# A change to a kernel

A Trainium2 kernel in raw Bass for eight cores. Each change is traced through the code before it is run; then its result is given, and at the end why.

## The inputs

From the reference program:

~~~python
kernel_name = 'mk_prb_d1_jaxref_2048_850e49'
def setup_inputs(seed: int = 0):
    np.random.seed(seed)
    _w = jnp.asarray
    def _L0_attn_setup():
        import jax, jax.numpy as jnp
        import numpy as np
        EMBED_DIM = 2048
        NUM_HEADS = 16
        HEAD_DIM = EMBED_DIM // NUM_HEADS
        KV_C = 512
        Q_C = 1536
        B, S = (2, 2048)
        SCALE = 1.0 / np.sqrt(HEAD_DIM)
        key = jax.random.key(seed)
        ks = jax.random.split(key, 6)
        init = lambda k, shape: jax.random.normal(k, shape, dtype=jnp.float32) / np.sqrt(shape[1])
        return {'x': jax.random.normal(ks[0], (B, S, EMBED_DIM), dtype=jnp.float32), 'w_dq': init(ks[1], (Q_C, EMBED_DIM)), 'w_uq': init(ks[2], (NUM_HEADS * HEAD_DIM, Q_C)), 'w_dkv': init(ks[3], (KV_C, EMBED_DIM)), 'w_ukv': init(ks[4], (2 * NUM_HEADS * HEAD_DIM, KV_C)), 'w_out': init(ks[5], (EMBED_DIM, EMBED_DIM))}
    _L0_attn_in = _L0_attn_setup()
    def _L0_ffn_setup():
        import jax, jax.numpy as jnp
        import numpy as np
        EPS = 1e-05
        def _weight_quant(w):
            scale = jnp.clip(jnp.mean(jnp.abs(w)), EPS, None)
            wq = jnp.clip(jnp.round(w / scale), -1.0, 1.0) * scale
            return w + jax.lax.stop_gradient(wq - w)
        def _act_quant(x):
            scale = 127.0 / jnp.clip(jnp.max(jnp.abs(x), axis=-1, keepdims=True), EPS, None)
            xq = jnp.clip(jnp.round(x * scale), -128.0, 127.0) / scale
            return x + jax.lax.stop_gradient(xq - x)
        def _bitlinear(x, w):
            return jnp.einsum('...i,oi->...o', _act_quant(x), _weight_quant(w))
        key = jax.random.key(seed)
        k1, k2, k3, k4 = jax.random.split(key, 4)
        d_model, d_ffn = (2048, 8192)
        B, S = (4, 2048)
        x = jax.random.normal(k1, (B, S, d_model), dtype=jnp.float32)
        w_gate = jax.random.normal(k2, (d_ffn, d_model), dtype=jnp.float32) * d_model ** (-0.5)
        w_up = jax.random.normal(k3, (d_ffn, d_model), dtype=jnp.float32) * d_model ** (-0.5)
        w_down = jax.random.normal(k4, (d_model, d_ffn), dtype=jnp.float32) * d_ffn ** (-0.5)
        return {'x': x, 'w_gate': w_gate, 'w_up': w_up, 'w_down': w_down}
    _L0_ffn_in = _L0_ffn_setup()
    _d = {
        "L0_attn_x": _L0_attn_in["x"],
        "L0_attn_w_dq": _L0_attn_in["w_dq"],
        "L0_attn_w_uq": _L0_attn_in["w_uq"],
        "L0_attn_w_dkv": _L0_attn_in["w_dkv"],
        "L0_attn_w_ukv": _L0_attn_in["w_ukv"],
        "L0_attn_w_out": _L0_attn_in["w_out"],
        "L0_ffn_w_gate": _L0_ffn_in["w_gate"],
        "L0_ffn_w_up": _L0_ffn_in["w_up"],
        "L0_ffn_w_down": _L0_ffn_in["w_down"],
    }
    _x0 = _d["L0_attn_x"]
    _d["L0_attn_x"] = jax.random.normal(jax.random.fold_in(jax.random.key(seed), 1), (2, 4096, 2048), dtype=_x0.dtype)
    del _x0
    return _d
~~~

## The kernel

This version passes the check below. Parts that the changes do not touch are left out, as marked.

~~~python
import math
import contextlib
import numpy as np
import ml_dtypes
import concourse.bass as bass
import concourse.mybir as mybir
from concourse.bass_utils import run_bass_kernel_spmd
F32 = mybir.dt.float32
BF16 = mybir.dt.bfloat16
F16 = mybir.dt.float16
I32 = mybir.dt.int32
I16 = mybir.dt.int16
AF = mybir.ActivationFunctionType
ALU = mybir.AluOpType
AX = mybir.AxisListType.X
NCORES = 8
D = 2048
FD = 16
QCD = 12
KVCD = 4
HN = 16
FF = 8192
FH = FF // 128
NK = 4608
# ... lines 25 to 39 stand in the diff
    xo_d = nc.dram_tensor("xo", [NQ, D], F32, kind="ExternalInput").ap()
    wdq_d = nc.dram_tensor("wdqT", [D, 1536], F32, kind="ExternalInput").ap()
    wuq_d = nc.dram_tensor("wuqT", [1536, D], F32, kind="ExternalInput").ap()
    wdkv_d = nc.dram_tensor("wdkvT", [D, 512], F32, kind="ExternalInput").ap()
    wukv_d = nc.dram_tensor("wukvT", [512, 2 * D], F32, kind="ExternalInput").ap()
    wo_d = nc.dram_tensor("wot", [FD, 128, D], F32, kind="ExternalInput").ap()
    wg_d = nc.dram_tensor("wgt", [FH, 128, D], F32, kind="ExternalInput").ap()
# ... lines 47 to 56 stand in the diff
    xqs_d = nc.dram_tensor("xqs", [FD, 128, NQ], BF16).ap()
    def at(name, shape, dt, kb):
# ... lines 59 to 65 stand in the diff
            ("sums_c", [128, 48], F32), ("sumsq_c", [128, 48], F32), ("lnt0", [128, 48], F32),
            ("lnt1", [128, 48], F32), ("lnt2", [128, 48], F32), ("scq", [128, 8], F32),
            ("xnmax", [128, 8], F32), ("acc3", [128, 4], F32), ("thr", [128, 16], F32),
# ... lines 69 to 77 left out
    scq, xnmax, acc3, thr = small["scq"], small["xnmax"], small["acc3"], small["thr"]
    sgs, hmax, dscl, hlow = small["sgs"], small["hmax"], small["dscl"], small["hlow"]
    vec, identf, auxs, cpool = small["vec"], small["identf"], small["auxs"], small["cpool"]
    onesf, cids = small["onesf"], small["cids"]
# ... lines 82 to 84 left out
    ckv = at("ckv", [128, KVCD, NK], BF16, 8)
    wukv = at("wukv", [128, KVCD, 2 * D], BF16, 44)
    qfm = at("qfm", [128, HN, NQ], BF16, 76)
    otall = at("otall", [128, HN, NQ], BF16, 108)
# ... lines 89 to 94 left out
    xts = (xt0, xt1)
# ... lines 96 to 99 left out
    qu_h = at("qu_h", [128, D], F16, 172)
    qu_g = at("qu_g", [128, D], F32, 180)
# ... lines 102 to 112 stand in the diff
    sgrow = at("sgrow", [128, NQ], F32, 72)
    gs = at("gs", [128, 2, NQ], F32, 76)
# ... lines 115 to 144 stand in the diff
    def sem(name):
        return stack.enter_context(nc.semaphore(name))
    bar = sem("bar")
    c_in, c_set = sem("c_in"), sem("c_set")
    x_in = (sem("x_in0"), sem("x_in1"))
    w_in = (sem("w_in0"), sem("w_in1"))
    p_in = (sem("p_in0"), sem("p_in1"))
    p_v, p_s = sem("p_v"), sem("p_s")
    wdkv_c = sem("wdkv_c")
    ln_sq, ln_sum, ln_v, ln_var = sem("ln_sq"), sem("ln_sum"), sem("ln_v"), sem("ln_var")
    ln_ln, ln_rstd, ln_nb, xn_rdy = sem("ln_ln"), sem("ln_rstd"), sem("ln_nb"), sem("xn_rdy")
    tp_mm, tp_ev = sem("tp_mm"), sem("tp_ev")
    dkv_mm, dkv_ev = sem("dkv_mm"), sem("dkv_ev")
    xq_m, xq_sc, xq_u, xq_h, xq_v = sem("xq_m"), sem("xq_sc"), sem("xq_u"), sem("xq_h"), sem("xq_v")
# ... lines 159 to 166 stand in the diff
                                               sem("sg_mm"), sem("sg_row"))
    gw_in, uw_in = (sem("gw_in0"), sem("gw_in1")), (sem("uw_in0"), sem("uw_in1"))
    gt_s, ut_s, tg_v, tu_v = sem("gt_s"), sem("ut_s"), sem("tg_v"), sem("tu_v")
# ... lines 170 to 173 left out
    hx_t, hx_v, dg_v, row_mm, row_v = sem("hx_t"), sem("hx_v"), sem("dg_v"), sem("row_mm"), sem("row_v")
# ... lines 175 to 177 left out
    xo_in, ao_in = (sem("xo_in0"), sem("xo_in1")), (sem("ao_in0"), sem("ao_in1"))
    y_o = tuple(sem("y_o%d" % i) for i in range(4))
    def barrier(e, k):
# ... lines 181 to 188 stand in the diff
        return hqi[0][:, n, :] if n < 48 else hqi[1][:, n - 48, :]
# ... lines 190 to 200 stand in the diff
            if h2 == 1:
                e.wait_ge(wdkv_c, 1)
# ... lines 203 to 213 left out
        for n in range(8):
            cc, h2 = divmod(n, 2)
# ... lines 216 to 220 left out
        for n in range(QCD + FD):
            src, nch, col = (wdq_d, FD, n) if n < QCD else (wuq_d, QCD, n - QCD)
            if n >= 2:
                e.wait_ge(wst_c, n - 1)
# ... lines 225 to 240 stand in the diff
                e.wait_ge(hs_o[n], 256)
                e.wait_ge(hm_v, 2 * FH)
# ... lines 243 to 278 left out
        for oc in range(4, FD):
# ... lines 280 to 284 left out
    def pool_prog(e):
# ... lines 286 to 307 left out
        for k in range(32):
            if k >= 2:
                e.wait_ge(p_s, 20 + k - 1)
# ... lines 311 to 321 stand in the diff
            e.wait_ge(h_v, n + 1)
            e.dma_start(out=hs_d[n], in_=hst[:, n % 4, :]).then_inc(hs_o[n % 4], 16)
        for oc in range(FD):
# ... lines 325 to 329 left out
        for oc in range(FD):
# ... lines 331 to 334 left out
    def act_prog(e):
        def ln_tile(it, own):
# ... lines 337 to 353 left out
            a = e.activation(out=xntb[:, it % 2, :], in_=buf[:], func=AF.Identity, scale=lnt1[:, c], bias=lnt2[:, c])
            if own:
# ... lines 356 to 362 stand in the diff
        for it in range(NQT):
            ln_tile(NKC + it, True)
            e.wait_ge(xq_sc, it + 1)
            e.activation(out=qu_u[:], in_=xnof[:, it % 2, :], func=AF.Identity, scale=scq[:, it:it + 1],
                         bias=F16B).then_inc(xq_u, 1)
# ... lines 368 to 372 left out
        for qc in range(QCD):
            e.wait_ge(p_in[0], 16 * (26 + qc + 1))
            e.activation(out=pd0[:], in_=pd0[:], func=AF.Abs, accum_out=acc_col(44 + qc)).then_inc(p_s, 1)
# ... lines 376 to 396 stand in the diff
                e.activation(out=twi[:, st % 3, 0, :], in_=gst[:, st % 2, :], func=AF.Identity, scale=thr[:, 0:1]
                             ).then_inc(gt_s, 1)
                e.wait_ge(uw_in[st % 2], 16 * (st // 2 + 1))
# ... lines 400 to 420 left out
        for m in range(16, FH):
            if m >= 22:
# ... lines 423 to 434 stand in the diff
        def ln_small(it):
            c = slice(it, it + 1)
# ... lines 437 to 448 left out
        def abs_sum(buf, slot, ready, k):
            e.wait_ge(p_in[slot], ready)
            e.reduce_sum(out=acc_col(k), in_=buf[:], axis=AX, apply_absolute_value=True).then_inc(p_v, 1)
# ... lines 452 to 496 left out
        for n in range(QCD + FD):
# ... lines 498 to 503 left out
            for half in range(2):
                e.wait_ge(qp_mm, 2 * n + half + 1)
                dst = qcfm[:, n, half * 512:(half + 1) * 512] if n < QCD else \
# ... lines 507 to 523 stand in the diff
            e.tensor_scalar(out=thr[:, 6:7], in0=auxs[:, 8:9], scalar1=1.0 / 127.0, scalar2=None, op0=ALU.mult
                            ).then_inc(sc_v, 1)
            e.tensor_scalar(out=thr[:, 8:9], in0=auxs[:, 9:10], scalar1=1.0 / 127.0, scalar2=None, op0=ALU.mult
# ... lines 527 to 532 left out
            e.tensor_scalar(out=sgs[:], in0=xnmax[:], scalar1=thr[:, 6:7], scalar2=None, op0=ALU.mult
                            ).then_inc(sc_v, 1)
            e.wait_ge(sc_v, 11)
            e.reciprocal(out=hlow[:], in_=hlow[:]).then_inc(sc_v, 1)
# ... lines 537 to 588 stand in the diff
                n = st - 2
# ... lines 590 to 603 stand in the diff
                    e.tensor_copy(out=hmx[:], in_=hst[:, 0, :]).then_inc(hm_v, 1)
                    e.tensor_copy(out=hmn[:], in_=hst[:, 0, :]).then_inc(hm_v, 1)
# ... lines 606 to 610 left out
        e.scalar_tensor_tensor(out=hmx[:], in0=hmn[:], scalar=-1.0, in1=hmx[:], op0=ALU.mult, op1=ALU.max
                               ).then_inc(hm_v, 1)
        def ao_evac(oc):
# ... lines 614 to 620 stand in the diff
                e.wait_ge(ao_o[0], 128)
                e.wait_ge(ao_o[1], 128)
            e.tensor_tensor(out=hqint(n), in0=hst[:, n % 4, :], in1=qrow[:], op=ALU.mult).then_inc(hq_v, 1)
# ... lines 624 to 626 left out
        def clip2(m):
# ... lines 628 to 634 stand in the diff
        e.tensor_scalar(out=vec[:, 1, :], in0=vec[:, 0, :], scalar1=1.0 / 127.0, scalar2=None, op0=ALU.mult
                        ).then_inc(hx_v, 1)
        e.tensor_tensor(out=vec[:, 3, :], in0=vec[:, 0, :], in1=xnmax[:], op=ALU.mult).then_inc(hx_v, 1)
        e.wait_ge(hx_v, 4)
        e.reciprocal(out=vec[:, 2, :], in_=vec[:, 1, :]).then_inc(hx_v, 1)
# ... lines 640 to 642 left out
        for t in range(8):
            e.tensor_scalar(out=dgh[:, t, :], in0=identf[:], scalar1=vec[:, 2, t:t + 1], scalar2=None,
                            op0=ALU.mult).then_inc(dg_v, 1)
        for t in range(8):
            e.tensor_scalar(out=dgd[:, t, :], in0=identf[:], scalar1=vec[:, 3, t:t + 1], scalar2=None,
# ... lines 648 to 655 stand in the diff
                ao_evac(oc)
# ... lines 657 to 683 left out
        for oc in range(4):
# ... lines 685 to 693 left out
        for oc in range(4, FD):
# ... lines 695 to 698 left out
    def pe_prog(e):
        def transposes(src, base):
            for fc in range(FD):
                if base + fc >= 4:
# ... lines 703 to 709 stand in the diff
            e.wait_ge(xn_rdy, it + 1)
            transposes(xntb[:, it % 2, :], 16 * it)
            if sl == 3:
                e.wait_ge(tp_ev, 16 * (it + 1))
                for cc in range(KVCD):
                    if gi >= 1:
                        e.wait_ge(dkv_ev, 4 * (gi - 1) + cc + 1)
                    for fc in range(FD):
                        mm = e.matmul(out=banks[cc], lhsT=wdkv[:, fc, cc * 128:(cc + 1) * 128],
# ... lines 719 to 729 left out
        for n in range(QCD + FD):
# ... lines 731 to 734 left out
            for half in range(2):
# ... lines 736 to 738 left out
                src = xnofm if n < QCD else qcfm
                for fc in range(nch):
                    mm = e.matmul(out=banks[i % 4], lhsT=wst_b[:, n % 2, fc, :],
# ... lines 742 to 834 stand in the diff
                                      rhs=xqfm[:, fc, half * 512:(half + 1) * 512],
                                      start=(fc == 0), stop=(fc == FD - 1))
                mm.then_inc((g_mm, u_mm)[gu], 1)
        def out_proj(oc):
            e.wait_ge(wo_in[oc % 6], 16 * (oc // 6 + 1))
            if oc >= 2:
# ... lines 841 to 847 stand in the diff
        e.wait_ge(h_v, FH - 1)
# ... lines 849 to 863 stand in the diff
            out_proj(oc)
        e.wait_ge(ao_v, FD)
        e.wait_ge(row_v, 2)
        for b in range(16):
            e.wait_ge(dq_v, b + 1)
            for hc in range(4 * b, 4 * b + 4):
                e.wait_ge(hq_s, hc + 1)
                for o in range(4):
                    for half in range(2):
                        mm = e.matmul(out=banks[2 * o + half], lhsT=td1[:, b % 2, hc % 4, o, :],
                                      rhs=hq(hc)[:, half * 512:(half + 1) * 512], start=(hc == 0), stop=(hc == FH - 1))
            mm.then_inc(d1_mm, 1)
        for oc in range(4, FD):
# ... lines 877 to 900 left out
            pool_prog(nc.gpsimd)
# ... lines 902 to 913 stand in the diff
def kernel(L0_attn_x, L0_attn_w_dq, L0_attn_w_uq, L0_attn_w_dkv, L0_attn_w_ukv,
# ... lines 915 to 929 left out
    wdt = np.ascontiguousarray(np.concatenate([wd1, wd2], axis=0))
# ... lines 931 to 952 stand in the diff
~~~

## The check

Each version is built for the chip and then run in the instruction-level simulator with its race detector on. The run must end, and the outputs must be finite and agree with the reference within bounds. A version can fail by a data race, a semaphore race, a deadlock, NaN or inf, wrong values, a read of memory that it has not written, or a refusal by the build. The simulator fills memory that was never written with NaN and refuses most reads of bytes that still belong to an earlier tile.

## Change 1, to the kernel above

~~~diff
--- before.py
+++ after.py
@@ -25,15 +25,26 @@
 NKC = 36
 NQ = 1024
 NQT = 8
-HPG = 2
-NGRP = HN // HPG
 SCALE = 1.0 / math.sqrt(128.0)
 F16B = 1536.0
 EPS = 1e-5
 EXPB = -5.0
+MASKED = -30000.0
 KB = 1024
 SB0 = 16512
 NW = float(D) * FF
+TILES = [0, 4, 1, 5, 2, 6, 3, 7] + list(range(8, NKC))
+def fills_of(h):
+    ks = [("k", h + 1, kt) for kt in range(9)] if h + 1 < HN else []
+    p = h // 2 + 1
+    vs = [("v", p, 9 * (h % 2) + i) for i in range(9)] if 2 * p < HN else []
+    return [f for pair in zip(ks, vs) for f in pair] if vs else ks
+FIRST_FILLS = [f for i in range(9) for f in (("k", 0, i), ("v", 0, 2 * i), ("v", 0, 2 * i + 1))]
+FILL_BASE = [len(FIRST_FILLS)]
+for _h in range(HN):
+    FILL_BASE.append(FILL_BASE[-1] + len(fills_of(_h)))
+FILL_NO = {f: i + 1 for i, f in enumerate(FIRST_FILLS + [f for h in range(HN) for f in fills_of(h)])}
+NFILL = FILL_BASE[-1]
 def build_nc():
     nc = bass.Bass("TRN2", target_bir_lowering=False)
     xk_d = nc.dram_tensor("xk", [NK, D], F32, kind="ExternalInput").ap()
@@ -47,10 +58,10 @@
     wu_d = nc.dram_tensor("wut", [FH, 128, D], F32, kind="ExternalInput").ap()
     wd_d = nc.dram_tensor("wdt", [FH, 128, D], F32, kind="ExternalInput").ap()
     xot_d = nc.dram_tensor("xot", [FD, 128, NQ], F32, kind="ExternalInput").ap()
-    masks_d = nc.dram_tensor("masks", [512, 512], BF16, kind="ExternalInput").ap()
+    masks_d = nc.dram_tensor("masks", [128, 128], BF16, kind="ExternalInput").ap()
     ones_d = nc.dram_tensor("onesc", [128, 128], BF16, kind="ExternalInput").ap()
     ident_d = nc.dram_tensor("identc", [128, 128], BF16, kind="ExternalInput").ap()
-    cid_d = nc.dram_tensor("cidc", [1, 4], I32, kind="ExternalInput").ap()
+    cid_d = nc.dram_tensor("cidc", [1, 8], I32, kind="ExternalInput").ap()
     y_d = nc.dram_tensor("y", [D, NQ], F32, kind="ExternalOutput").ap()
     hs_d = nc.dram_tensor("hs", [FH, 128, NQ], F32).ap()
     aos_d = nc.dram_tensor("aos", [FD, 128, NQ], BF16).ap()
@@ -59,7 +70,8 @@
         return nc.alloc_sbuf_tensor_at(name, shape, dt, offset=SB0 + int(kb * KB))
     identb = at("identb", [128, 128], BF16, 0)
     onesb = at("onesb", [128, 128], BF16, 0.25)
-    masksb = at("masksb", [128, 4, 512], BF16, 0.5)
+    masksb = at("masksb", [128, 128], BF16, 206)
+    qcur = at("qcur", [128, 2, NQ], BF16, 0.5)
     small = {}
     off = 4.5 * KB
     for name, shape, dt in (
@@ -102,11 +114,12 @@
     wst_f = at("wst_f", [128, 2, D], F32, 148)
     wst_b = at("wst_b", [128, 2, FD, 128], BF16, 164)
     qcfm = at("qcfm", [128, QCD, NQ], BF16, 172)
-    kg = at("kg", [128, HPG, NK], BF16, 140)
-    vg = at("vg", [128, NKC, HPG * 128], BF16, 158)
-    ptile = at("ptile", [128, 2, HPG, 512], BF16, 176)
-    recip_s = at("recip_s", [128, 1024], F32, 180)
-    rep_s = at("rep_s", [128, 2, 512], F32, 184)
+    kg = at("kg", [128, 2, NK], BF16, 140)
+    vg = at("vg", [128, 2, NKC, 256], BF16, 158)
+    ptile = at("ptile", [128, 4, 512], BF16, 194)
+    xth = at("xth", [128, 2, 1024], F32, 198)
+    lns = (at("lns0", [128, NQ], F32, 132), at("lns1", [128, NQ], F32, 76))
+    raws = (at("raws0", [128, NQ], F32, 136), at("raws1", [128, NQ], F32, 80))
     xqfm = at("xqfm", [128, FD, NQ], BF16, 8)
     gst = at("gst", [128, 2, D], F32, 40)
     ust = at("ust", [128, 2, D], F32, 56)
@@ -115,30 +128,30 @@
     hmx = at("hmx", [128, NQ], F32, 84)
     hmn = at("hmn", [128, NQ], F32, 100)
     dgh = at("dgh", [128, 8, 128], F32, 88)
-    dga = at("dga", [128, 8, 128], F32, 188)
-    wob = at("wob", [128, 6, FD, 128], BF16, 140)
-    tw = at("tw", [128, 3, 2, FD, 128], BF16, 164)
-    twi = at("twi", [128, 3, 2, FD * 128], I16, 164)
-    hst = at("hst", [128, 4, NQ], F32, 188)
+    dga = at("dga", [128, 8, 128], F32, 84)
+    wob = at("wob", [128, 6, FD, 128], BF16, 182)
+    tw = at("tw", [128, 3, 2, FD, 128], BF16, 158)
+    twi = at("twi", [128, 3, 2, FD * 128], I16, 158)
+    hst = at("hst", [128, 4, NQ], F32, 140)
     drow = at("drow", [128, NQ], F32, 0.5)
     qrow = at("qrow", [128, NQ], F32, 104)
     hqs = (at("hqa", [128, 48, NQ], BF16, 8), at("hqb", [128, 16, NQ], BF16, 108))
     hqi = (at("hqai", [128, 48, NQ], I16, 8), at("hqbi", [128, 16, NQ], I16, 108))
     dgd = at("dgd", [128, 8, 128], F32, 92)
     aob = at("aob", [128, 2, NQ], BF16, 96)
-    td1 = at("td1", [128, 2, 4, 4, 128], BF16, 164)
-    td1i = at("td1i", [128, 2, D], I16, 164)
-    dst = at("dst", [128, 2, D], F32, 172)
-    td2 = at("td2", [128, 6, 16, 128], BF16, 140)
-    td2i = at("td2i", [128, 6, D], I16, 140)
-    xos = at("xos", [128, 2, NQ], F32, 164)
+    td1 = at("td1", [128, 2, 4, 4, 128], BF16, 158)
+    td1i = at("td1i", [128, 2, D], I16, 158)
+    dst = at("dst", [128, 2, D], F32, 166)
+    td2 = at("td2", [128, 6, 16, 128], BF16, 182)
+    td2i = at("td2i", [128, 6, D], I16, 182)
+    xos = at("xos", [128, 2, NQ], F32, 158)
     aoi = at("aoi", [128, 2, NQ], BF16, 104)
     pas = (at("pa0", [128, D], F32, 76), at("pa1", [128, D], F32, 84))
     wdst = at("wdst", [128, FD, 256], F32, 92)
     pc0 = at("pc0", [128, D], F32, 180)
     pd0 = at("pd0", [128, D], F32, 196)
     pes = (at("pe0", [128, D], F32, 108), at("pe1", [128, D], F32, 116))
-    accTw = at("accTw", [128, 3, 64], F32, 204)
+    accTw = at("accTw", [128, 3, 128], F32, 206.25)
     pp = tuple(nc.alloc_psum_tensor("pp%d" % i, [128, 1024], F32) for i in range(4))
     banks = tuple(pp[i // 2][:, 512 * (i % 2):512 * (i % 2) + 512] for i in range(8))
     stack = contextlib.ExitStack()
@@ -159,8 +172,8 @@
     wukv_c, xqs_o = sem("wukv_c"), (sem("xqs_o0"), sem("xqs_o1"))
     wst_c, qp_mm, qp_ev = sem("wst_c"), sem("qp_mm"), sem("qp_ev")
     kv_mm, kv_ev = sem("kv_mm"), sem("kv_ev")
-    sc_mm, ex_s, mk_v, pv_mm = sem("sc_mm"), sem("ex_s"), sem("mk_v"), sem("pv_mm")
-    rc_v, rep_mm, rep_v, fin_v = sem("rc_v"), sem("rep_mm"), sem("rep_v"), sem("fin_v")
+    sc_mm, ex_s, pv_mm = sem("sc_mm"), sem("ex_s"), sem("pv_mm")
+    raw_v, ln_s, rc_s, fin_v, t0_v, qc_v = sem("raw_v"), sem("ln_s"), sem("rc_s"), sem("fin_v"), sem("t0_v"), sem("qc_v")
     op_mm, ao_v, ao_o = sem("op_mm"), sem("ao_v"), (sem("ao_o0"), sem("ao_o1"))
     wo_in = tuple(sem("wo_in%d" % i) for i in range(6))
     xqf_in, sc_v, sc_t, sg_v, sg_mm, sg_row = (sem("xqf_in"), sem("sc_v"), sem("sc_t"), sem("sg_v"),
@@ -181,8 +194,8 @@
         e.drain().then_inc(bar, 1)
         e.wait_ge(bar, 5 * k)
     scale_blocks = [w[k] for w in (wg_d, wu_d, wd_d) for k in range(FH)]
-    def acc_col(k):
-        return accTw[:, k // 64, k % 64:k % 64 + 1]
+    def acc_col(k, half=0):
+        return accTw[:, k // 64, 2 * (k % 64) + half:2 * (k % 64) + half + 1]
     def hq(n):
         return hqs[0][:, n, :] if n < 48 else hqs[1][:, n - 48, :]
     def hqint(n):
@@ -190,11 +203,10 @@
     TP_OWN = 16 * NKC
     TP_XQ = 16 * (NKC + NQT)
     def sync_prog(e):
-        for p in range(4):
-            e.dma_start(out=masksb[:, p, :], in_=masks_d[p * 128:(p + 1) * 128, :]).then_inc(c_in, 16)
+        e.dma_start(out=masksb[:], in_=masks_d).then_inc(c_in, 16)
         e.dma_start(out=onesb[:], in_=ones_d).then_inc(c_in, 16)
         e.dma_start(out=identb[:], in_=ident_d).then_inc(c_in, 16)
-        e.dma_start(out=cids[0:1, 0:4], in_=cid_d).then_inc(c_in, 16)
+        e.dma_start(out=cids[0:1, 0:8], in_=cid_d).then_inc(c_in, 16)
         for it in range(2):
             e.dma_start(out=xts[it][:], in_=xk_d[it * 128:(it + 1) * 128, :]).then_inc(x_in[it], 16)
         for h2 in range(2):
@@ -225,16 +237,18 @@
             e.dma_start(out=wst_f[:, n % 2, 0:nch * 128].rearrange("p (f c) -> p f c", c=128),
                         in_=src[0:nch * 128, col * 128:col * 128 + 128].rearrange("(f p) c -> p f c", p=128)
                         ).then_inc(w_in[n % 2], 16)
-        e.wait_ge(kv_ev, 54 * NGRP)
+        e.wait_ge(kv_ev, NFILL)
         e.dma_start(out=xqfm[:], in_=xqs_d.rearrange("f p c -> p f c")).then_inc(xqf_in, 16)
-        for n in range(2):
-            e.dma_start(out=gst[:, n, :], in_=wg_d[n]).then_inc(gw_in[n], 16)
-            e.dma_start(out=ust[:, n, :], in_=wu_d[n]).then_inc(uw_in[n], 16)
-        barrier(e, 4)
-        for n in range(2, FH):
-            e.wait_ge(gt_s, n - 1)
+        for n in range(FH):
+            if n in (2, 3):
+                e.wait_ge(t0_v, 2 * n - 3)
+            elif n >= 4:
+                e.wait_ge(gt_s, n - 3)
             e.dma_start(out=gst[:, n % 2, :], in_=wg_d[n]).then_inc(gw_in[n % 2], 16)
-            e.wait_ge(ut_s, n - 1)
+            if n in (2, 3):
+                e.wait_ge(t0_v, 2 * n - 2)
+            elif n >= 4:
+                e.wait_ge(ut_s, n - 3)
             e.dma_start(out=ust[:, n % 2, :], in_=wu_d[n]).then_inc(uw_in[n % 2], 16)
         def load_h(n):
             if n < 4:
@@ -311,11 +325,13 @@
             e.dma_start(out=pes[k % 2][:], in_=scale_blocks[56 + k]).then_inc(p_in[k % 2], 16)
         e.wait_ge(p_s, 52)
         e.wait_ge(qp_ev, 2 * (QCD + FD))
-        for k in range(104):
+        for k in range(208):
             if k >= 2:
                 e.wait_ge(p_v, NKC + k - 1)
-            e.dma_start(out=xts[k % 2][:], in_=scale_blocks[88 + k]).then_inc(p_in[k % 2], 16)
-        barrier(e, 4)
+            e.dma_start(out=xth[:, k % 2, :], in_=scale_blocks[88 + k // 2][:, 1024 * (k % 2):1024 * (k % 2) + 1024]
+                        ).then_inc(p_in[k % 2], 16)
+        e.wait_ge(p_v, NKC + 208)
+        e.wait_ge(pv_mm, NKC * HN)
         for oc in range(6):
             e.dma_start(out=wob[:, oc, :, :].rearrange("p f c -> p (f c)"), in_=wo_d[oc]).then_inc(wo_in[oc], 16)
         for n in range(FH):
@@ -356,7 +372,7 @@
                 a = e.activation(out=xnof[:, it % 2, :], in_=buf[:], func=AF.Identity, scale=lnt1[:, c],
                                  bias=lnt2[:, c])
             a.then_inc(xn_rdy, 1)
-        e.wait_ge(c_set, 5)
+        e.wait_ge(c_set, 6)
         for it in range(NKC):
             ln_tile(it, False)
         barrier(e, 1)
@@ -376,21 +392,31 @@
         for k in range(32):
             e.wait_ge(p_in[k % 2], 16 * ((38 if k % 2 == 0 else 18) + k // 2 + 1))
             e.activation(out=pes[k % 2][:], in_=pes[k % 2][:], func=AF.Abs, accum_out=acc_col(56 + k)).then_inc(p_s, 1)
-        cid = e.alloc_register("cid_s")
-        e.reg_load(cid, cids[0:1, 0:1])
-        for g in range(NGRP):
-            for c in range(NCORES):
-                with e.If_eq(cid, c):
-                    for j in range(NKC):
-                        e.wait_ge(sc_mm, NKC * g + j + 1)
-                        if j >= 2:
-                            e.wait_ge(pv_mm, NKC * g + j - 1)
-                        e.activation(out=ptile[:, j % 2, :, :].rearrange("p h c -> p (h c)"),
-                                     in_=pp[1 + j % 2][:], func=AF.Exp, scale=SCALE,
-                                     bias=EXPB).then_inc(ex_s, 1)
-        barrier(e, 4)
+        def log_sums(h):
+            e.wait_ge(pv_mm, NKC * (h + 1))
+            if h >= 1:
+                e.wait_ge(fin_v, h)
+            e.activation(out=lns[h >= 4][:], in_=pp[1][:], func=AF.Ln).then_inc(ln_s, 1)
+        def inv_sums(h):
+            e.wait_ge(ln_s, h + 1)
+            e.activation(out=lns[h >= 4][:], in_=lns[h >= 4][:], func=AF.Exp, scale=-1.0).then_inc(rc_s, 1)
+        for h in range(HN):
+            for t in range(NKC):
+                n = NKC * h + t
+                q0 = 128 * (TILES[t] % 4) if TILES[t] < 8 else 0
+                e.wait_ge(sc_mm, n + 1)
+                if n >= 4:
+                    e.wait_ge(pv_mm, n - 3)
+                e.activation(out=ptile[:, n % 4, q0:512], in_=banks[4 + n % 3][:, q0:512], func=AF.Exp, scale=SCALE,
+                             bias=EXPB).then_inc(ex_s, 1)
+                if h >= 1 and t == 1:
+                    log_sums(h - 1)
+                if h >= 1 and t == 5:
+                    inv_sums(h - 1)
+        log_sums(HN - 1)
+        inv_sums(HN - 1)
         for st in range(FH + 2):
-            if st < FH:
+            if 2 <= st < FH:
                 if st >= 3:
                     e.wait_ge(u_mm, st - 2)
                 e.wait_ge(gw_in[st % 2], 16 * (st // 2 + 1))
@@ -423,12 +449,13 @@
                 e.wait_ge(d2_mm, m - 21)
             tern_wd(m, td2i[:, (m - 16) % 6, :])
     def dve_prog(e):
-        e.wait_ge(c_in, 16 * 7)
+        e.wait_ge(c_in, 16 * 4)
         e.memset(cpool[:, 0:1], EPS).then_inc(c_set, 1)
         e.memset(cpool[:, 1:2], EXPB).then_inc(c_set, 1)
         e.memset(cpool[:, 2:3], F16B).then_inc(c_set, 1)
         e.memset(onesf[:], 1.0).then_inc(c_set, 1)
         e.tensor_copy(out=identf[:], in_=identb[:]).then_inc(c_set, 1)
+        e.memset(accTw[:], 0.0).then_inc(c_set, 1)
         for h2 in range(2):
             e.wait_ge(w_in[h2], 16)
             e.tensor_copy(out=wdkv[:, :, h2 * 256:(h2 + 1) * 256], in_=wdst[:]).then_inc(wdkv_c, 1)
@@ -507,17 +534,48 @@
                     qfm[:, n - QCD, half * 512:(half + 1) * 512]
                 e.tensor_copy(out=dst, in_=banks[(2 * n + half) % 4]).then_inc(qp_ev, 1)
         e.wait_ge(p_s, 52)
-        cid = e.alloc_register("cid_v")
-        e.reg_load(cid, cids[0:1, 0:1])
-        pk = 0
+        def abs_half(k):
+            e.wait_ge(p_in[k % 2], 16 * ((54 if k % 2 == 0 else 34) + k // 2 + 1))
+            e.reduce_sum(out=acc_col(88 + k // 2, k % 2), in_=xth[:, k % 2, :], axis=AX,
+                         apply_absolute_value=True).then_inc(p_v, 1)
+        def fill_evac(f, bank):
+            kind, i, j = f
+            e.wait_ge(kv_mm, FILL_NO[f])
+            if kind == "k":
+                e.tensor_copy(out=kg[:, i % 2, j * 512:(j + 1) * 512], in_=bank).then_inc(kv_ev, 1)
+            else:
+                e.tensor_copy(out=vg[:, i % 2, 2 * j:2 * j + 2, :].rearrange("p j c -> p (j c)"), in_=bank
+                              ).then_inc(kv_ev, 1)
+        def q_copy(h):
+            if h >= 2:
+                e.wait_ge(sc_mm, NKC * (h - 1))
+            e.tensor_copy(out=qcur[:, h % 2, :], in_=qfm[:, h, :]).then_inc(qc_v, 1)
+        def raw_copy(h):
+            e.wait_ge(pv_mm, NKC * (h + 1))
+            if h >= 1:
+                e.wait_ge(fin_v, h)
+            e.tensor_copy(out=raws[h >= 4][:], in_=pp[0][:]).then_inc(raw_v, 1)
+        def normalise(h):
+            e.wait_ge(raw_v, h + 1)
+            e.wait_ge(rc_s, h + 1)
+            e.tensor_tensor(out=otall[:, h, :], in0=raws[h >= 4][:], in1=lns[h >= 4][:], op=ALU.mult
+                            ).then_inc(fin_v, 1)
+        def tern_first(n, gu):
+            e.wait_ge((gw_in, uw_in)[gu][n], 16)
+            e.wait_ge(pv_mm, NKC * 14)
+            e.tensor_scalar(out=twi[:, n, gu, :], in0=(gst, ust)[gu][:, n, :], scalar1=thr[:, gu:gu + 1],
+                            scalar2=None, op0=ALU.mult).then_inc(t0_v, 1)
+            e.wait_ge(t0_v, 2 * n + gu + 1)
+            e.tensor_scalar(out=tw[:, n, gu, :, :].rearrange("p f c -> p (f c)"), in0=twi[:, n, gu, :],
+                            scalar1=-1.0, scalar2=1.0, op0=ALU.max, op1=ALU.min).then_inc((tg_v, tu_v)[gu], 1)
         def weight_scales():
-            e.wait_ge(p_v, NKC + 104)
+            e.wait_ge(p_v, NKC + 208)
             for mi in range(3):
                 e.reduce_sum(out=acc3[:, mi:mi + 1], in_=accTw[:, mi, :], axis=AX).then_inc(sc_v, 1)
             e.wait_ge(sc_t, 1)
-            e.tensor_copy(out=auxs[0:1, 4:7], in_=pp[0][0:1, 0:3]).then_inc(sc_v, 1)
+            e.tensor_copy(out=auxs[0:1, 4:7], in_=banks[7][0:1, 0:3]).then_inc(sc_v, 1)
             e.wait_ge(sc_t, 2)
-            e.tensor_scalar(out=auxs[:, 8:11], in0=pp[0][:, 512:515], scalar1=1.0 / NW, scalar2=EPS,
+            e.tensor_scalar(out=auxs[:, 8:11], in0=banks[7][:, 0:3], scalar1=1.0 / NW, scalar2=EPS,
                             op0=ALU.mult, op1=ALU.max).then_inc(sc_v, 1)
             e.wait_ge(sc_v, 5)
             e.reciprocal(out=thr[:, 0:3], in_=auxs[:, 8:11]).then_inc(sc_v, 1)
@@ -537,52 +595,41 @@
             for t in range(8):
                 e.tensor_scalar(out=dga[:, t, :], in0=identf[:], scalar1=sgs[:, t:t + 1], scalar2=None,
                                 op0=ALU.mult).then_inc(sg_v, 1)
-            e.wait_ge(sg_mm, 1)
-            e.tensor_copy(out=sgrow[:], in_=pp[2][:]).then_inc(sg_row, 1)
-        for g in range(NGRP):
-            h0 = g * HPG
-            for i in range(54):
-                e.wait_ge(kv_mm, 54 * g + i + 1)
-                if i < 18:
-                    kt, hh = divmod(i, 2)
-                    e.tensor_copy(out=kg[:, hh, kt * 512:(kt + 1) * 512], in_=banks[2 + i % 4]).then_inc(kv_ev, 1)
-                else:
-                    jj = i - 18
-                    e.tensor_copy(out=vg[:, jj, :], in_=banks[2 + jj % 4][:, 0:HPG * 128]).then_inc(kv_ev, 1)
-                if (i + 1) % 4 == 0 and i + 1 <= 52:
-                    abs_sum(xts[pk % 2], pk % 2, 16 * ((54 if pk % 2 == 0 else 34) + pk // 2 + 1), 88 + pk)
+            for half in range(2):
+                e.wait_ge(sg_mm, half + 1)
+                e.tensor_copy(out=sgrow[:, half * 512:(half + 1) * 512], in_=banks[7]).then_inc(sg_row, 1)
+        e.wait_ge(qp_ev, 2 * (QCD + FD))
+        q_copy(0)
+        for i, f in enumerate(FIRST_FILLS):
+            fill_evac(f, banks[4 + i % 4])
+        pk = 0
+        for h in range(HN):
+            fl = fills_of(h)
+            if h >= 1:
+                raw_copy(h - 1)
+            for i, f in enumerate(fl):
+                fill_evac(f, banks[7])
+                if i == 2 and h >= 1:
+                    normalise(h - 1)
+                if i == 4:
+                    q_copy(h + 1)
+                if 2 <= i <= 16 and pk < 208:
+                    abs_half(pk)
                     pk += 1
-            if g == NGRP - 1:
+            if not fl:
+                normalise(h - 1)
                 weight_scales()
-            for c in range(NCORES):
-                with e.If_eq(cid, c):
-                    n_a = 4 * (c + 1)
-                    for half in range(2):
-                        last = n_a - 1 if half == 0 else NKC - 1
-                        for mp in range(4):
-                            j = last - 3 + mp
-                            e.wait_ge(ex_s, NKC * g + j + 1)
-                            for hh in range(HPG):
-                                m = e.tensor_tensor(out=ptile[:, j % 2, hh, :], in0=ptile[:, j % 2, hh, :],
-                                                    in1=masksb[:, mp, :], op=ALU.mult)
-                            m.then_inc(mk_v, 1)
-                        e.wait_ge(pv_mm, NKC * g + last + 1)
-                        e.reciprocal(out=recip_s[0:64, 0:512], in_=banks[6][0:64, :])
-                        e.reciprocal(out=recip_s[0:64, 512:1024], in_=banks[7][0:64, :]).then_inc(rc_v, 1)
-                        for hh in range(HPG):
-                            n = 4 * g + 2 * half + hh + 1
-                            e.wait_ge(rep_mm, n)
-                            e.tensor_copy(out=rep_s[:, hh, :], in_=banks[7]).then_inc(rep_v, 1)
-                            e.wait_ge(rep_v, n)
-                            e.tensor_tensor(out=otall[:, h0 + hh, half * 512:(half + 1) * 512], in0=banks[hh],
-                                            in1=rep_s[:, hh, :], op=ALU.mult).then_inc(fin_v, 1)
-        barrier(e, 4)
+                for n in range(2):
+                    tern_first(n, 0)
+                    tern_first(n, 1)
+        raw_copy(HN - 1)
+        normalise(HN - 1)
         for st in range(FH + 2):
-            if st < FH:
-                e.wait_ge(gt_s, st + 1)
+            if 2 <= st < FH:
+                e.wait_ge(gt_s, st - 1)
                 e.tensor_scalar(out=tw[:, st % 3, 0, :, :].rearrange("p f c -> p (f c)"), in0=twi[:, st % 3, 0, :],
                                 scalar1=-1.0, scalar2=1.0, op0=ALU.max, op1=ALU.min).then_inc(tg_v, 1)
-                e.wait_ge(ut_s, st + 1)
+                e.wait_ge(ut_s, st - 1)
                 e.tensor_scalar(out=tw[:, st % 3, 1, :, :].rearrange("p f c -> p (f c)"), in0=twi[:, st % 3, 1, :],
                                 scalar1=-1.0, scalar2=1.0, op0=ALU.max, op1=ALU.min).then_inc(tu_v, 1)
             if st >= 2:
@@ -590,14 +637,14 @@
                 e.wait_ge(g_mm, n + 1)
                 if n >= 2:
                     e.wait_ge(h_v, n - 1)
-                e.tensor_tensor(out=gs[:, n % 2, :], in0=pp[2 * (n % 2)][:], in1=sgrow[:], op=ALU.mult
+                e.tensor_tensor(out=gs[:, n % 2, :], in0=pp[2 * ((n + 1) % 2)][:], in1=sgrow[:], op=ALU.mult
                                 ).then_inc(gs_v, 1)
                 e.wait_ge(si_s, n + 1)
                 e.wait_ge(u_mm, n + 1)
                 if n >= 4:
                     e.wait_ge(hs_o[n % 4], 16 * (n // 4))
                     e.wait_ge(hm_v, 2 * (n - 3))
-                e.tensor_tensor(out=hst[:, n % 4, :], in0=pp[2 * (n % 2) + 1][:], in1=gs[:, n % 2, :], op=ALU.mult
+                e.tensor_tensor(out=hst[:, n % 4, :], in0=pp[2 * ((n + 1) % 2) + 1][:], in1=gs[:, n % 2, :], op=ALU.mult
                                 ).then_inc(h_v, 1)
                 e.wait_ge(h_v, n + 1)
                 if n == 0:
@@ -614,7 +661,7 @@
             e.wait_ge(op_mm, 2 * oc + 2)
             if oc >= 2:
                 e.wait_ge(ao_o[oc % 2], 16 * (oc // 2))
-            e.tensor_copy(out=aob[:, oc % 2, :], in_=pp[oc % 2][:]).then_inc(ao_v, 1)
+            e.tensor_copy(out=aob[:, oc % 2, :], in_=pp[2 + oc % 2][:]).then_inc(ao_v, 1)
         def hq_round(n):
             e.wait_ge(hb_in[n % 4], 16 * (n // 4 + 1))
             if n == 44:
@@ -628,7 +675,7 @@
             sl = (m - 16) % 6
             clip_wd(m, td2[:, sl, :, :].rearrange("p f c -> p (f c)"), td2i[:, sl, :])
         e.wait_ge(hx_t, 1)
-        e.reduce_max(out=vec[:, 0, :], in_=pp[2].ap().rearrange("p (t c) -> p t c", c=128), axis=AX).then_inc(hx_v, 1)
+        e.reduce_max(out=vec[:, 0, :], in_=pp[0].ap().rearrange("p (t c) -> p t c", c=128), axis=AX).then_inc(hx_v, 1)
         e.wait_ge(hx_v, 1)
         e.tensor_tensor(out=vec[:, 0, :], in0=vec[:, 0, :], in1=hlow[:], op=ALU.max).then_inc(hx_v, 1)
         e.wait_ge(hx_v, 2)
@@ -648,8 +695,8 @@
                             op0=ALU.mult).then_inc(dg_v, 1)
         ao_evac(0)
         e.wait_ge(row_mm, 1)
-        e.tensor_copy(out=qrow[:], in_=pp[2][:]).then_inc(row_v, 1)
-        e.tensor_copy(out=drow[:], in_=pp[3][:]).then_inc(row_v, 1)
+        e.tensor_copy(out=qrow[:], in_=pp[0][:]).then_inc(row_v, 1)
+        e.tensor_copy(out=drow[:], in_=pp[1][:]).then_inc(row_v, 1)
         e.wait_ge(row_v, 2)
         for oc in range(FD):
             if oc >= 1:
@@ -703,7 +750,7 @@
                     e.wait_ge(tp_ev, base + fc - 3)
                 e.matmul(out=banks[4 + fc % 4][:, 0:128], lhsT=src[:, fc * 128:(fc + 1) * 128], rhs=identb[:],
                          start=True, stop=True).then_inc(tp_mm, 1)
-        e.wait_ge(c_in, 16 * 7)
+        e.wait_ge(c_in, 16 * 4)
         e.wait_ge(wdkv_c, 2)
         for it in range(NKC):
             gi, sl = divmod(it, 4)
@@ -742,93 +789,117 @@
                                   rhs=src[:, fc, half * 512:(half + 1) * 512],
                                   start=(fc == 0), stop=(fc == nch - 1))
                 mm.then_inc(qp_mm, 1)
-        cid = e.alloc_register("cid_t")
-        e.reg_load(cid, cids[0:1, 0:1])
+        qsel = []
+        for i in range(3):
+            r = e.alloc_register("qsel%d" % i)
+            e.reg_load(r, cids[0:1, i:i + 1])
+            qsel.append(e.snap(r, donate=True, min_val=0, max_val=512))
         e.wait_ge(qp_ev, 2 * (QCD + FD))
-        for g in range(NGRP):
-            h0 = g * HPG
-            if g >= 1:
-                e.wait_ge(ex_s, NKC * g)
-            for i in range(54):
-                if i >= 4:
-                    e.wait_ge(kv_ev, 54 * g + (i - 3 if i < 18 or i >= 20 else i - 1))
-                if i < 18:
-                    kt, hh = divmod(i, 2)
-                    for cc in range(KVCD):
-                        mm = e.matmul(out=banks[2 + i % 4], lhsT=wukv[:, cc, (h0 + hh) * 128:(h0 + hh + 1) * 128],
-                                      rhs=ckv[:, cc, kt * 512:(kt + 1) * 512],
-                                      start=(cc == 0), stop=(cc == KVCD - 1))
+        def fill_mm(f, bank, lo, hi):
+            kind, i, j = f
+            for u in range(lo, hi):
+                if kind == "k":
+                    mm = e.matmul(out=bank, lhsT=wukv[:, u, i * 128:(i + 1) * 128],
+                                  rhs=ckv[:, u, j * 512:(j + 1) * 512], start=(u == 0), stop=(u == 3))
                 else:
-                    jj = i - 18
-                    for cc in range(KVCD):
-                        mm = e.matmul(out=banks[2 + jj % 4][:, 0:HPG * 128], lhsT=ckv[:, cc, jj * 128:(jj + 1) * 128],
-                                      rhs=wukv[:, cc, D + h0 * 128:D + (h0 + HPG) * 128],
-                                      start=(cc == 0), stop=(cc == KVCD - 1))
+                    for sub in range(2):
+                        cc = 2 * (u % 2) + sub
+                        jj = 2 * j + u // 2
+                        mm = e.matmul(out=bank[:, 256 * (u // 2):256 * (u // 2) + 256],
+                                      lhsT=ckv[:, cc, jj * 128:(jj + 1) * 128],
+                                      rhs=wukv[:, cc, D + i * 256:D + (i + 1) * 256], start=(cc == 0), stop=(cc == 3))
+            if hi == 4:
                 mm.then_inc(kv_mm, 1)
-            e.wait_ge(kv_ev, 54 * (g + 1))
-            if g >= 1:
-                e.wait_ge(fin_v, 4 * g)
-            if g == NGRP - 1:
+        for i, f in enumerate(FIRST_FILLS):
+            if i >= 4:
+                e.wait_ge(kv_ev, i - 3)
+            fill_mm(f, banks[4 + i % 4], 0, 4)
+        def columns(key):
+            if key < 8:
+                return slice(512 * (key // 4) + 128 * (key % 4), 512 * (key // 4) + 512)
+            slot = (key - 8) // 4
+            return slice(0, 512) if slot < 4 else bass.ds(qsel[slot - 4], 512)
+        def score(n):
+            h, t = divmod(n, NKC)
+            key = TILES[t]
+            if n >= 3:
+                e.wait_ge(ex_s, n - 2)
+            e.wait_ge(kv_ev, len(FIRST_FILLS) if h == 0 else FILL_NO["k", h, key // 4])
+            e.wait_ge(qc_v, h + 1)
+            kt = kg[:, h % 2, key * 128:(key + 1) * 128]
+            bank = banks[4 + n % 3]
+            if key < 8:
+                q0 = 128 * (key % 4)
+                e.matmul(out=bank[:, q0:512], lhsT=kt, rhs=qcur[:, h % 2, columns(key)],
+                         start=True, stop=False)
+                e.matmul(out=bank[:, q0:q0 + 128], lhsT=identb[:], rhs=masksb[:], start=False, stop=True
+                         ).then_inc(sc_mm, 1)
+            else:
+                e.matmul(out=bank, lhsT=kt, rhs=qcur[:, h % 2, columns(key)], start=True, stop=True
+                         ).then_inc(sc_mm, 1)
+        def weigh(n):
+            h, t = divmod(n, NKC)
+            key = TILES[t]
+            e.wait_ge(ex_s, n + 1)
+            if h >= 1 and t == 0:
+                e.wait_ge(ln_s, h)
+                e.wait_ge(raw_v, h)
+            if h >= 1:
+                e.wait_ge(kv_ev, FILL_NO["v", h // 2, key // 2])
+            q0 = 128 * (key % 4) if key < 8 else 0
+            cols = columns(key)
+            first, last = t < 2, t >= NKC - 2
+            e.matmul(out=pp[1][:, cols], lhsT=onesb[:], rhs=ptile[:, n % 4, q0:512], start=first, stop=last,
+                     skip_group_check=True)
+            e.matmul(out=pp[0][:, cols], lhsT=vg[:, (h // 2) % 2, key, (h % 2) * 128:(h % 2) * 128 + 128],
+                     rhs=ptile[:, n % 4, q0:512], start=first, stop=last, skip_group_check=True).then_inc(pv_mm, 1)
+        def scale_step(t):
+            if t == 2:
                 e.wait_ge(sc_v, 3)
-                e.matmul(out=pp[0][0:1, 0:3], lhsT=onesf[:, 0:1], rhs=acc3[:, 0:3], start=True, stop=True
+                e.matmul(out=banks[7][0:1, 0:3], lhsT=onesf[:, 0:1], rhs=acc3[:, 0:3], start=True, stop=True
                          ).then_inc(sc_t, 1)
+            elif t == 6:
                 e.wait_ge(sc_v, 4)
-                e.matmul(out=pp[0][:, 512:515], lhsT=onesf[0:1, :], rhs=auxs[0:1, 4:7], start=True, stop=True
+                e.matmul(out=banks[7][:, 0:3], lhsT=onesf[0:1, :], rhs=auxs[0:1, 4:7], start=True, stop=True
                          ).then_inc(sc_t, 1)
-                e.wait_ge(sg_v, 8)
-                for half in range(2):
-                    mm = e.matmul(out=banks[4 + half], lhsT=onesf[:],
-                                  rhs=dga[:, 4 * half:4 * half + 4, :].rearrange("p t c -> p (t c)"),
-                                  start=True, stop=True)
-                mm.then_inc(sg_mm, 1)
-                e.wait_ge(sg_row, 1)
-            for c in range(NCORES):
-                with e.If_eq(cid, c):
-                    n_a = 4 * (c + 1)
-                    def scores(j):
-                        if j >= 2:
-                            e.wait_ge(ex_s, NKC * g + j - 1)
-                        q0 = 0 if j < n_a else 512
-                        for hh in range(HPG):
-                            mm = e.matmul(out=banks[2 + 2 * (j % 2) + hh], lhsT=kg[:, hh, j * 128:(j + 1) * 128],
-                                          rhs=qfm[:, h0 + hh, q0:q0 + 512], start=True, stop=True)
-                        mm.then_inc(sc_mm, 1)
-                    scores(0)
-                    for j in range(NKC):
-                        half = 0 if j < n_a else 1
-                        first, last = (0, n_a - 1) if half == 0 else (n_a, NKC - 1)
-                        if j + 1 < NKC and j + 1 != n_a:
-                            scores(j + 1)
-                        if j > last - 4:
-                            e.wait_ge(mk_v, 8 * g + 4 * half + j - (last - 4))
-                        else:
-                            e.wait_ge(ex_s, NKC * g + j + 1)
-                        if j == n_a:
-                            e.wait_ge(fin_v, 4 * g + 2)
-                        for hh in range(HPG):
-                            e.matmul(out=banks[6 + hh][0:64, :], lhsT=onesb[:, 0:64],
-                                     rhs=ptile[:, j % 2, hh, :], start=(j == first), stop=(j == last))
-                        for hh in range(HPG):
-                            mm = e.matmul(out=banks[hh], lhsT=vg[:, j, hh * 128:(hh + 1) * 128],
-                                          rhs=ptile[:, j % 2, hh, :], start=(j == first), stop=(j == last))
-                        mm.then_inc(pv_mm, 1)
-                        if j == last:
-                            e.wait_ge(rc_v, 2 * g + half + 1)
-                            for hh in range(HPG):
-                                if hh == 1:
-                                    e.wait_ge(fin_v, 4 * g + 2 * half + 1)
-                                e.matmul(out=banks[7], lhsT=onesf[0:1, :], rhs=recip_s[0:1, 512 * hh:512 * hh + 512],
-                                         start=True, stop=True).then_inc(rep_mm, 1)
-                            if j + 1 < NKC:
-                                scores(j + 1)
-        barrier(e, 4)
+            elif t in (14, 18):
+                half = (t - 14) // 4
+                if half == 0:
+                    e.wait_ge(sg_v, 8)
+                else:
+                    e.wait_ge(sg_row, 1)
+                e.matmul(out=banks[7], lhsT=onesf[:],
+                         rhs=dga[:, 4 * half:4 * half + 4, :].rearrange("p t c -> p (t c)"),
+                         start=True, stop=True).then_inc(sg_mm, 1)
+        score(0)
+        score(1)
+        for h in range(HN):
+            fl = fills_of(h)
+            for t in range(NKC):
+                n = NKC * h + t
+                i = t // 2
+                if n + 2 < NKC * HN:
+                    score(n + 2)
+                if t == 0 and fl:
+                    e.wait_ge(kv_ev, FILL_BASE[h])
+                    fill_mm(fl[0], banks[7], 0, 3)
+                if t % 2 == 1 and i < len(fl):
+                    fill_mm(fl[i], banks[7], 3, 4)
+                weigh(n)
+                if t % 2 == 0 and 0 < i < len(fl):
+                    e.wait_ge(kv_ev, FILL_BASE[h] + i)
+                    fill_mm(fl[i], banks[7], 0, 3)
+                if h == HN - 1:
+                    scale_step(t)
         e.wait_ge(xqf_in, 16)
         for n in range(FH):
             for gu in range(2):
                 e.wait_ge((tg_v, tu_v)[gu], n + 1)
                 if n >= 2:
                     e.wait_ge((gs_v, h_v)[gu], n - 1)
-                b0 = 4 * (n % 2) + 2 * gu
+                elif n == 1:
+                    e.wait_ge((raw_v, ln_s)[gu], HN)
+                b0 = 4 * ((n + 1) % 2) + 2 * gu
                 for fc in range(FD):
                     for half in range(2):
                         mm = e.matmul(out=banks[b0 + half], lhsT=tw[:, n % 3, gu, fc, :],
@@ -841,7 +912,7 @@
                 e.wait_ge(ao_v, oc - 1)
             for half in range(2):
                 for ic in range(FD):
-                    mm = e.matmul(out=banks[2 * (oc % 2) + half], lhsT=wob[:, oc % 6, ic, :],
+                    mm = e.matmul(out=banks[4 + 2 * (oc % 2) + half], lhsT=wob[:, oc % 6, ic, :],
                                   rhs=otall[:, ic, half * 512:(half + 1) * 512],
                                   start=(ic == 0), stop=(ic == FD - 1))
                 mm.then_inc(op_mm, 1)
@@ -849,15 +920,15 @@
         out_proj(0)
         e.wait_ge(hm_v, 2 * FH + 1)
         for t in range(8):
-            mm = e.transpose(out=pp[2][:, t * 128:(t + 1) * 128], in_=hmx[:, t * 128:(t + 1) * 128], identity=identf[:])
+            mm = e.transpose(out=pp[0][:, t * 128:(t + 1) * 128], in_=hmx[:, t * 128:(t + 1) * 128], identity=identf[:])
         mm.then_inc(hx_t, 1)
         out_proj(1)
         e.wait_ge(dg_v, 16)
         for half in range(2):
-            e.matmul(out=banks[4 + half], lhsT=onesf[:],
+            e.matmul(out=banks[half], lhsT=onesf[:],
                      rhs=dgh[:, 4 * half:4 * half + 4, :].rearrange("p t c -> p (t c)"), start=True, stop=True)
         for half in range(2):
-            mm = e.matmul(out=banks[6 + half], lhsT=onesf[:],
+            mm = e.matmul(out=banks[2 + half], lhsT=onesf[:],
                           rhs=dgd[:, 4 * half:4 * half + 4, :].rearrange("p t c -> p (t c)"), start=True, stop=True)
         mm.then_inc(row_mm, 1)
         for oc in range(2, FD):
@@ -902,12 +973,11 @@
     stack.close()
     return nc
 _BF = ml_dtypes.bfloat16
+def halves_of(c):
+    pair = ((0, c), (1, 7 - c))
+    return pair if c >= 4 else (pair[1], pair[0])
 def _consts():
-    masks = np.zeros((512, 512), dtype=_BF)
-    for p in range(4):
-        kk = np.arange(128)[:, None]
-        qq = np.arange(512)[None, :]
-        masks[p * 128:(p + 1) * 128, :] = (qq >= kk + p * 128).astype(_BF)
+    masks = np.where(np.arange(128)[None, :] >= np.arange(128)[:, None], 0.0, MASKED).astype(_BF)
     ones = np.ones((128, 128), dtype=_BF)
     ident = np.eye(128, dtype=np.float32).astype(_BF)
     return masks, ones, ident
@@ -931,22 +1001,20 @@
     masks, ones, ident = _consts()
     in_maps = []
     for c in range(NCORES):
-        KA = 512 * (c + 1)
-        KBn = NK - KA
-        xk = np.ascontiguousarray(np.concatenate([x[0, :KA], x[1, :KBn]], axis=0))
-        xo = np.ascontiguousarray(np.concatenate([x[0, KA - 512:KA], x[1, KBn - 512:KBn]], axis=0))
+        (b0, i0), (b1, i1) = halves_of(c)
+        xo = np.concatenate([x[b0, 512 * i0:512 * i0 + 512], x[b1, 512 * i1:512 * i1 + 512]], axis=0)
+        xk = np.concatenate([xo, x[b0, :512 * i0], x[b1, :512 * i1]], axis=0)
         in_maps.append(dict(xk=xk, xo=xo, wdqT=wdqT, wuqT=wuqT, wdkvT=wdkvT,
                             wukvT=wukvT, wot=wot, wgt=wgt, wut=wut, wdt=wdt,
                             xot=np.ascontiguousarray(xo.T).reshape(FD, 128, NQ),
                             masks=masks, onesc=ones, identc=ident,
-                            cidc=np.full((1, 4), c, np.int32)))
+                            cidc=np.array([[0 if i0 > s else 512 for s in (4, 5, 6, 7, 7, 7, 7, 7)]], np.int32)))
     nc = build_nc()
     res = run_bass_kernel_spmd(nc, in_maps, core_ids=list(range(NCORES)))
     out = np.empty((2, 4096, D), dtype=np.float32)
     for c in range(NCORES):
         y = np.asarray(res.results[c]["y"], dtype=np.float32).T
-        KA = 512 * (c + 1)
-        KBn = NK - KA
-        out[0, KA - 512:KA] = y[0:512]
-        out[1, KBn - 512:KBn] = y[512:1024]
+        (b0, i0), (b1, i1) = halves_of(c)
+        out[b0, 512 * i0:512 * i0 + 512] = y[0:512]
+        out[b1, 512 * i1:512 * i1 + 512] = y[512:1024]
     return out
~~~

### Trace

1. Hunks in order.
 - Constants: `TILES`, `fills_of`, `FILL_NO`.
 - Inputs: `masks` [128,128], `cidc` [1,8].
 - SBUF: `ptile`, `tw`, `wob`, `hst`, `td1`, `td2`, `accTw` and others move; `vg` grows; `qcur`, `xth`, `lns`, `raws` are new.
 - Semaphores: `mk_v`, `rc_v`, `rep_*` go; `raw_v`, `ln_s`, `rc_s`, `t0_v`, `qc_v` arrive.
 - Sync: xqfm/gst/ust loads without barrier 4.
 - Pool: 208 half-row loads into `xth`.
 - ACT: exp per tile, `log_sums`, `inv_sums`.
 - DVE: fills on bank 7, `raw_copy`, `normalise`, `weight_scales`, `tern_first`.
 - PE: `score`, `weigh`, `fill_mm`, `scale_step`.
 - FFN, out_proj: PSUM pairs swapped.
 - Host: keys reordered by `halves_of`.

2. Space. `kg` is 2·4608·2 = 18 KiB at 140..158. `vg` is 2·36·256·2 = 36 KiB at 158..194. `ptile` takes 194..198, `xth` 198..206, `masksb` 206..206.25, and `accTw` 1536 bytes up to 207.75. The end is 16512 + 207.75·1024 = 229248 bytes, under 224 KiB = 229376. It fits. The shape of `cids` and some neighbours are in lines left out.

3. Overlays in attention. Do `lns1` (76..80) and `raws1` (80..84) overwrite live `qfm` heads 0 to 3? They are used for h >= 4, and `log_sums(4)` waits `pv_mm` 180, long after `q_copy(3)`. `lns0`/`raws0` at 132..140 are `otall` heads 12 to 15, used only for h < 4. These are disjoint in time.

4. Overlays at the end. `tern_first` writes 158..174, `vg` slot 0, last read by heads 12 and 13; `e.wait_ge(pv_mm, NKC * 14)` covers that. `twi` slot 2 (174..182) touches `vg` slot 1, but ACT writes it after `log_sums(15)` waited `pv_mm` 576. `wob` at 182..206 follows Pool's waits on `p_v` 244 and `pv_mm` 576.

5. Host mapping. For c = 5: halves (0,5), (1,2), so slots 0..4 belong to half 0 and slots 5, 6 to half 1; `cidc` gives 0, 512, 512. For c = 0: (1,7), (0,0) gives 0, 0, 0. i0 is always at least 4, so slots 0..3 are static. Rows are 1024 + 512·7 = 4608. The values are right.

6. Mask. `identb` times `masksb` adds -30000 where query < key, on the 128 diagonal columns; the first matmul with start=True set those bits, so the second adds. Scaled, it is about -2650, and exp gives 0. The builder's treatment of the unequal stop regions is not stated by the Trainium skill.

7. Sums. t = 0 starts half 0 (key 0), t = 1 starts half 1 (key 4), each over a full bank. Narrower or register-chosen columns follow with start=False. The page "PSUM — Partial Sum Buffer" says that such a matmul adds where the bit is set; it is set over the whole bank. `weigh` at t = 0 waits `ln_s` and `raw_v` before clearing.

8. Fills. First fills number 27; heads 0..13 have 18 each, head 14 has 9, head 15 has none: 27 + 252 + 9 = 288 = 144 K + 144 V. Bank 7 reuse waits `kv_ev` FILL_BASE[h] + i. Halves of the absolute sum: 15 per head for 14 heads is 210, enough for 208; `p_in` targets start at 54 and 34 and match the earlier loads.

9. Tile pipeline. `score(n)` waits `ex_s` n-2 for bank n % 3; exp n waits `pv_mm` n-3 for ptile n % 4. With a lookahead of two, PE in iteration n has issued scores up to n+2.

10. Head change, middle head h = 5. ACT runs exp for t = 0 and 1, then `log_sums(4)` waits `pv_mm` 180; scores 180 and 181 were issued in the last two iterations of head 4, so ACT gets there. DVE does `raw_copy(4)`, evacuates fills 0, 1, 2, then `normalise(4)` waits `rc_s` 5. ACT raises that after exp t = 5. PE's first wait that needs DVE past `normalise` is at t = 8, `kv_ev` base + 4, needing evacuation 3. By then the score for t = 5 is long issued. No cycle in the middle heads.

11. Last head, h = 15, where `fills_of(15)` is empty. DVE: `raw_copy(14)`, an empty loop, then
 `if not fl: normalise(h - 1); weight_scales()`.
 `normalise(14)` starts with `e.wait_ge(raw_v, 15)` and `e.wait_ge(rc_s, 15)`. The three `reduce_sum(... acc3 ...)` that give `sc_v` 1 to 3 come after it in DVE program order.

12. Who raises `rc_s` to 15? Only `inv_sums(14)`, called by ACT under `if h >= 1 and t == 5`, after the exp of n = 540 + 5 = 545. That exp waits `sc_mm` n + 1 = 546.

13. Who raises `sc_mm` to 546? `score(545)`, issued by PE as `score(n + 2)` in iteration n = 543, t = 3. Does PE reach t = 3? Iteration t = 2 (n = 542) issues `score(544)`, `weigh(542)`, then `scale_step(2)`, whose first line is `e.wait_ge(sc_v, 3)`. At this point `sc_mm` is 545.

14. Could `sc_v` be 3 from another place? Inside `weight_scales` the later wait `sc_v` 5 follows three reduces, one copy and one tensor_scalar, so the count starts from 0 there, and no printed line outside raises it. Hence PE at t = 2 waits for DVE's reduces, DVE waits for `rc_s` 15, ACT waits for `sc_mm` 546, and PE must pass t = 2 to issue it. The cycle closes whatever the timing.

15. Can any party be past its point earlier? ACT must take exps in order and calls `inv_sums(14)` only at t = 5; PE cannot have issued more than t = 4. DVE has no other path to `weight_scales`. With `scale_step` at t = 6 the need would be harmless, but the first step is at t = 2.

16. Remaining places, briefly. FFN n = 0 uses pp[2] and pp[3], after banks 4 to 7 are drained; n = 1 uses pp[0] and pp[1] after `raw_v` and `ln_s` 16. `hmx` over `dga` at 84..88 is written after `sg_mm` 2. Nothing there precedes the cycle.

17. Weighing. The cycle of steps 11 to 14 is certain on every schedule and every core; no earlier race, bad value or uninitialised read showed in the printed lines. The open builder questions (stop regions, register-selected PSUM columns) are not shown to fail. The forecast is a deadlock in the last head: PE at `sc_v` 3, DVE at `rc_s` 15, ACT at `sc_mm` 546.

Verdict before the run: it deadlocks (chance of passing: 3 in 100).

### Result

The version deadlocked.

~~~text
DeadlockException: Deadlock detected!
simulate(): machine quiescent with 5 timeline(s) still parked — deadlock:
  Core 0: DVE waits for ACT, ACT waits for PE, PE waits for DVE.
  Core 0: DVE is stuck at I-4466 (EventSemaphore, just before kernel.py:561): rc_s (Sem142) is 14 and must be >= 15. ACT I-8342 (Activation, kernel.py:402) would add 1, but comes 4 instructions after I-8338, where ACT is stuck; 1 more instruction would add to it.
  Core 0: ACT is stuck at I-8338 (EventSemaphore, just before kernel.py:410): sc_mm (Sem137) is 545 and must be >= 546. PE I-18914 (Matmult, kernel.py:835) would add 1, but comes 6 instructions after I-18908, where PE is stuck; 30 more instructions would add to it.
  Core 0: PE is stuck at I-18908 (EventSemaphore, just before kernel.py:859): sc_v (Sem157) is 0 and must be >= 3. DVE I-4469 (TensorReduce, kernel.py:574) would add 1, but comes 3 instructions after I-4466, where DVE is stuck; 11 more instructions would add to it.
  Core 0: SP is stuck at I-303 (EventSemaphore, just before kernel.py:247): t0_v (Sem144) is 0 and must be >= 1. DVE I-4500 (TensorScalarPtr, kernel.py:566) would add 1, but comes 34 instructions after I-4466, where DVE is stuck; 3 more instructions would add to it.
  Core 0: PL is stuck at I-26888 (EventSemaphore, just before kernel.py:336): pv_mm (Sem139) is 543 and must be >= 576. PE I-18918 (Matmult, kernel.py:854) would add 1, but comes 10 instructions after I-18908, where PE is stuck; 32 more instructions would add to it.
~~~

## Trying a fix

Steps 11 to 15 found this cycle: DVE waits in `normalise(14)` with `rc_s` 14 below 15, ACT waits with `sc_mm` 545 below 546, and PE waits in `scale_step(2)` with `sc_v` 0 below 3. The SP (`t0_v`) and PL (`pv_mm`) lines only follow from it.

~~~diff
--- before.py
+++ after.py
@@ -855,9 +855,9 @@
                      rhs=ptile[:, n % 4, q0:512], start=first, stop=last, skip_group_check=True).then_inc(pv_mm, 1)
         def scale_step(t):
-            if t == 2:
+            if t == 6:
                 e.wait_ge(sc_v, 3)
                 e.matmul(out=banks[7][0:1, 0:3], lhsT=onesf[:, 0:1], rhs=acc3[:, 0:3], start=True, stop=True
                          ).then_inc(sc_t, 1)
-            elif t == 6:
+            elif t == 10:
                 e.wait_ge(sc_v, 4)
                 e.matmul(out=banks[7][:, 0:3], lhsT=onesf[0:1, :], rhs=auxs[0:1, 4:7], start=True, stop=True
~~~

By t = 6 PE has issued scores up to t = 8, so ACT can finish the exp of t = 5 and raise `rc_s` to 15 before PE waits for `sc_v` 3. The second step at t = 10 still precedes those at 14 and 18, so bank 7 keeps its order. No count or address changes. The remaining risk is a fault in the feed-forward part or in left-out lines, which the deadlock kept from running. Chance of passing: 85 in 100.

The patched version failed with a data race.

~~~text
RaceCondition: Single-core race (core 0)
WRITE(gs_97) without proper synchronization with prior op READ(lns1_90) which is DVE instruction #1802, but this WRITE is only synchronized with DVE instructions through #1801.
Prior Instruction I-4523 : DVE TensorTensor out=[dt.bfloat16@otall_69_set+15360:[[16384, 128], [1, 1024]]] in=[dt.float32@raws1_92_set:[[1024, 128], [1, 1024]], dt.float32@lns1_90_set:[[1024, 128], [1, 1024]]] op=AluOpType.mult  update:S[fin_v]++1
Current Instruction I-4529 : DVE TensorTensor out=[dt.float32@gs_97_set:[[2048, 128], [1, 1024]]] in=[dt.float32@pp2_set:[[1024, 128], [1, 1024]], dt.float32@sgrow_96_set:[[1024, 128], [1, 1024]]] op=AluOpType.mult  update:S[gs_v]++1
~~~

### A second try, on top of the first

The first fault is gone: the last head now runs through, and the deadlock had hidden a race. I-4523 is `normalise(15)`: it reads `lns1` (76..80) and `raws1` (80..84) and raises `fin_v` to 16. I-4529 is the product for n = 0, and writes `gs` slot 0 at 76..80. Both run on DVE, but program order alone is not accepted. The highest DVE instruction that the waits cover is #1801, while the reader is #1802. `raw_copy` waits `fin_v` only for a later head, and after head 15 none follows. The new overlay and the removed `barrier(e, 4)` set this off. A repair has to order `normalise(15)` before `gs` slot 0 is written; a wait for `fin_v` 16 does that. One wait after `normalise(HN - 1)` covers slot 1 over `raws1` as well.

~~~diff
--- before.py
+++ after.py
@@ -625,4 +625,5 @@
         raw_copy(HN - 1)
         normalise(HN - 1)
+        e.wait_ge(fin_v, HN)
         for st in range(FH + 2):
             if 2 <= st < FH:
~~~

`fin_v` gains one count per head, 16 in all, and `normalise(15)` waits only for `raw_v` 16 and `rc_s` 16, which DVE and ACT raise without waiting for any `gs` write. The wait therefore adds no cycle, and it orders both reads before `gs`. The printed slot and PSUM reuses after it recount well: n = 1 waits `raw_v` and `ln_s` 16, and the projection uses banks 4 to 7 after `h_v` 63. Left-out lines of the later phases remain a risk. Chance of passing: 82 in 100.

The patched version passed the check.

The run confirms that both patches together pass; the patched version was not run on a chip. Moving the two steps and adding the wait cures both faults and keeps the change. What it gives up is that the first two scale steps each stand four tiles later in the last head. The wait follows `normalise(15)` at once, so it stands earlier than the first `gs` write needs. The race message names slot 0 only; slot 1 rests on the printed offsets. The printed lines show no further place.

## Why change 1 failed

Each engine runs its own stream in order and parks at an unmet wait; that comes from the code and the message. The Trainium skill ("Debugging Trainium Hangs") lists unsatisfiable waits as a hang cause, so a chip would hang too (not run). In the passing kernel PE's scale matmuls stood before the last group's scores, and `weight_scales()` before that group's finishing waits.

The second fault has its own rule, which the race message shows: a DVE write over bytes that an earlier DVE instruction reads needs a wait that covers the reader or an explicit drain, even though both run on DVE. In the passing kernel `gs` shared no bytes with a buffer that the last normalisation read, and `barrier(e, 4)`, with its drain, stood between attention and the first `gs` write. Whether a chip would overwrite `lns1` too early was not run.

The trace in hindsight. Steps 11 to 14 decided the forecast, and step 15 already noted that a first scale step at t = 6 would be harmless. The recount also gives 288 fills, `pv_mm` 543 after `weigh(542)`, and 229248 bytes. Step 16 did not examine `gs` (76..84) over `lns1` and `raws1`, which `normalise(15)` reads; the first try's run then reported that overlap as a race, and the patched version orders it. The pass settles that the build and the simulator accept the stop regions and the register-chosen columns.

To carry over. When one-off work is folded into a software pipeline, write down for each engine the order of its waits in the iteration where that work occurs, and check that the producer's side does not first wait for a later tile that the consumer has yet to issue. When a barrier goes, list each overlay it separated and find the wait that covers the last read or write of the old bytes, on the same engine too.
